# A change to a kernel

A Trainium2 kernel in raw Bass. Each change is traced through the code before it is run; then its result is given, and at the end why.

## The inputs

From the reference program:

~~~python
kernel_name = 'mk_hybrid_d1_jaxref_r8_55ced4'
~~~

The reference program's inputs, by name, type and shape:

~~~text
L0_attn_a_x: float32 [8, 256, 256]
L0_attn_a_nu_log: float32 [32]
L0_attn_a_theta_log: float32 [32]
L0_attn_a_B_re: float32 [32, 256]
L0_attn_a_B_im: float32 [32, 256]
L0_attn_a_C_re: float32 [256, 32]
L0_attn_a_C_im: float32 [256, 32]
L0_attn_a_D: float32 [256]
L0_attn_b_Wq: float32 [256, 256]
L0_attn_b_bq: float32 [256]
L0_attn_b_Wk: float32 [256, 256]
L0_attn_b_bk: float32 [256]
L0_attn_b_Wv: float32 [256, 256]
L0_attn_b_bv: float32 [256]
L0_attn_b_Wo: float32 [256, 256]
L0_attn_b_bo: float32 [256]
L0_ffn_W_up: float32 [1024, 256]
L0_ffn_W_gate: float32 [1024, 256]
L0_ffn_W_down: float32 [256, 1024]
~~~

## The kernel

This version passes the check below. Parts that the changes do not touch are left out, as marked.

~~~python
import concourse.bass as bass
from concourse import mybir
from contextlib import ExitStack
def hybrid_block_kernel(nc, x, nu, theta, b_re, b_im, c_re, c_im, dvec,
                        wq, bq, wk, bk, wv, bv, wo, bo, w_up, w_gate, w_down, out):
    F32, F16, BF16, I32 = mybir.dt.float32, mybir.dt.float16, mybir.dt.bfloat16, mybir.dt.int32
    ALU, ACT, AX = mybir.AluOpType, mybir.ActivationFunctionType, mybir.AxisListType
    P = 128
    B, T, D = x.shape
    TT = T // P
    KD = D // P
    FE = w_up.shape[1]
    NE = FE // P
    H = 16
    HD = D // H
# ... lines 16 to 18 left out
    NG = H // HG
# ... lines 20 to 32 left out
    with ctx:
        def sb(name, shape, dt):
            return ctx.enter_context(nc.sbuf_tensor(name, shape, dt))
        def sem(name):
            return ctx.enter_context(nc.semaphore(name))
        wu_q = sb("wu_q", [P, KD, FE], F16)
        wg_q = sb("wg_q", [P, KD, FE], F16)
        wd_q = sb("wd_q", [P, NE, D], F16)
        wq_s = sb("wq_s", [P, KD, D], F32)
        wk_s = sb("wk_s", [P, KD, D], F32)
        wv_s = sb("wv_s", [P, KD, D], F32)
        wo_s = sb("wo_s", [P, KD, D], F32)
# ... lines 45 to 47 left out
        bv_b = sb("bv_b", [P, D], F32)
        bo_b = sb("bo_b", [P, D], F32)
        d_b = sb("d_b", [P, D], F32)
        bu_w = sb("bu_w", [P, KD, 2, 4 * NST], F32)
        c_w = sb("c_w", [P, D], F32)
# ... lines 53 to 65 left out
        expo = sb("expo", [P, 2], F32)
        wsum = sb("wsum", [P, 4], F32)
        wscale = sb("wscale", [P, 4], F32)
        whalf = sb("whalf", [P, 2, 4], F32)
        k_tanh = sb("k_tanh", [P, 1], F32)
        k_down = sb("k_down", [P, 2], F32)
        w_f = [sb(f"w_f{m}", [P, KD * FE], F32) for m in range(3)]
        absw = sb("absw", [P, KD * FE], F32)
        below = sb("below", [P, KD * FE], F16)
        turn = sb("turn", [P, 3, T], F32)
        sin_t = sb("sin_t", [P, T], F32)
        cos_t = sb("cos_t", [P, T], F32)
# ... lines 78 to 84 stand in the diff
        xd = sb("xd", [P, TT, D], F32)
        h = [sb(f"h{n}", [P, TT, D], F32) for n in range(4)]
        stats = sb("stats", [P, 4, TT, 6], F32)
        mv = sb("mv", [P, 4, TT, 2], F32)
        vs = sb("vs", [P, 4, TT], F32)
        rstd = sb("rstd", [P, 4, TT], F32)
        hT = {n: sb(f"h{n}T", [P, KD, T], F32) for n in (0, 2)}
        hT_hi = {n: sb(f"h{n}T_hi", [P, KD, T], F16) for n in (1, 3)}
        hT_lo = {n: sb(f"h{n}T_lo", [P, KD, T], F16) for n in (1, 3)}
        rec = sb("rec", [P, 4, T], F32)
        rec_o = sb("rec_o", [P, T], F32)
        th = sb("th", [P, 3, T], F32)
        up1 = sb("up1", [P, 2, T], F32)
        hid = sb("hid", [P, 2, 2, T], F32)
        hid_hi = sb("hid_hi", [P, NE, T], F16)
        hid_lo = sb("hid_lo", [P, NE, T], F16)
# ... lines 101 to 113 left out
        o = sb("o", [P, TT, D], F32)
# ... lines 115 to 140 left out
        s_mv = [sem(f"moments{n}_ready") for n in range(4)]
# ... lines 142 to 145 left out
        s_hi = [sem(f"norm{n}T_copied") for n in range(4)]
# ... lines 147 to 154 left out
        s_ug = [sem(f"up_gate{f}_done") for f in range(2)]
        s_th = [sem(f"tanh{f}_done") for f in range(2)]
        s_up1 = [sem(f"gated_up{f}_ready") for f in range(2)]
        s_hid = [sem(f"hidden{f}_ready") for f in range(2)]
        s_hhi = [sem(f"hidden{f}_high_ready") for f in range(2)]
        s_hlo = [sem(f"hidden{f}_low_ready") for f in range(2)]
        s_dn = [sem(f"down{f}_done") for f in range(2)]
        s_res = [sem(f"ffn{f}_residual_ready") for f in range(2)]
        s_qk = sem("qk_done")
        s_v = sem("v_done")
        s_vr = sem("v_ready")
        s_qkb = sem("biased_qk_ready")
# ... lines 167 to 170 left out
        s_max = sem("max_done")
        s_mp = sem("max_part_steps")
        s_mt = sem("max_transposed")
        s_ms = sem("max_rows_ready")
        s_mr = sem("max_rows_in")
        s_lt = sem("logits_t_done")
        s_exp = sem("exp_done")
        s_msk = sem("masked")
        s_pv = sem("pv_done")
        s_uc = sem("heads_copied")
        s_ut = sem("heads_turned")
        s_rs = sem("row_sums_inverted")
# ... lines 183 to 189 stand in the diff
        s_out = sem("out_written")
        N2 = 2 * NG
        small = [
            (d_b[:, :], dvec.partition_broadcast(P)),
            (c_w[0:NST, :], c_re), (c_w[NST:2 * NST, :], c_im),
            (c_w[2 * NST:3 * NST, :], c_im), (c_w[3 * NST:4 * NST, :], c_re),
            (bq_c[:, :], bq), (bk_c[:, :], bk),
            (bv_b[:, :], bv.partition_broadcast(P)), (bo_b[:, :], bo.partition_broadcast(P)),
            (wq_s[:, :, :], wq.rearrange("(k p) o -> p k o", p=P)),
            (wk_s[:, :, :], wk.rearrange("(k p) o -> p k o", p=P)),
            (wv_s[:, :, :], wv.rearrange("(k p) o -> p k o", p=P)),
            (wo_s[:, :, :], wo.rearrange("(k p) o -> p k o", p=P)),
# ... lines 202 to 206 left out
        def settled(eng):
            eng.nop(nofuse=True)
        block = ctx.enter_context(nc.Block())
        @block.sync
        def _(sp):
            x_v = x.rearrange("b (t p) d -> b p t d", p=P)
            o_v = out.rearrange("b (t p) d -> b p t d", p=P)
            sp.dma_start(nu_c[:, :], nu).then_inc(s_nu, 16)
            sp.dma_start(th_c[:, :], theta).then_inc(s_nu, 16)
            sp.dma_start(xin[:, :, :], x_v[0]).then_inc(s_x, 16)
            for dst, src in small[:13]:
                sp.dma_start(dst, src).then_inc(s_w, 16)
            for m, w in enumerate((w_up, w_gate, w_down)):
                sp.dma_start(w_f[m][:, :].rearrange("p (k e) -> p k e", e=w.shape[1]),
                             w.rearrange("(k p) e -> p k e", p=P)).then_inc(s_wf[m], 16)
            for dst, src in small[13:]:
                sp.dma_start(dst, src).then_inc(s_w, 16)
            def load_x(q):
                sp.wait_ge(s_xd, q * TT)
                sp.wait_ge(s_h[0], q)
                sp.dma_start(xin[:, :, :], x_v[q]).then_inc(s_x, 16)
            def write_parts(q):
                sp.wait_ge(s_p2, q + 1)
                sp.dma_start(scratch.rearrange("a k p t -> p (a k) t"),
                             parts[:, :, :, :].rearrange("p a k t -> p (a k) t")).then_inc(s_sw, 16)
            def stacks(q):
                sp.wait_ge(s_sw, q * 16 + 16)
                for c in range(6):
                    for stack, part, base in ((q_st, Q_PART[c], 0), (k_st, K_PART[c], KD)):
                        sp.dma_start(stack[c * HD:(c + 1) * HD].rearrange("i (k g) t -> i k (g t)", k=KD),
                                     scratch[part, base:base + KD].rearrange("k (i g) t -> i k (g t)", g=HT)
                                     ).then_inc(s_st, 16)
            def max_rows(q):
                sp.wait_ge(s_ms, q + 1)
                for a in range(3):
                    sp.dma_start(q_st[CR + a:CR + a + 1], nmax_t[a * H:(a + 1) * H]).then_inc(s_mr, 16)
            def store(q):
                sp.wait_ge(s_res[1], q + 1)
                sp.dma_start(o_v[q], x4[:, :, :]).then_inc(s_out, 16)
            def trip(b, att=True, qkv=True, load=True, ffn=True):
                if load:
                    load_x(b + 3)
                if att:
# ... lines 250 to 265 stand in the diff
            with nc.sync.Fori(1, B - 3) as b:
                trip(b)
            for b in range(B - 3, B):
                trip(b, load=False, qkv=b + 1 < B)
            store(B - 1)
            sp.wait_ge(s_out, B * 16)
        @block.gpsimd
        def _(pool):
            g = nc.gpsimd
            n = [0]
            def link(ins):
                n[0] += 1
# ... lines 278 to 286 left out
            def norm_rstd(n_, q):
                pool.wait_ge(s_mv[n_], q + 1)
                settled(pool)
                g.tensor_scalar(vs[:, n_], mv[:, n_, :, 1], LN_EPS, NORM_SCALE[n_] ** -2,
                                ALU.add, ALU.mult).then_inc(s_vs[n_], 1)
                pool.wait_ge(s_vs[n_], q + 1)
                g.tensor_tensor(rstd[:, n_], vs[:, n_], expo[:, 0:1].to_broadcast([P, TT]),
                                ALU.pow).then_inc(s_rstd[n_], 1)
            def skip(q):
                pool.wait_ge(s_h[0], q + 1)
                for t in range(TT):
                    g.tensor_tensor(xd[:, t], h[0][:, t], d_b[:, :], ALU.mult).then_inc(s_dh, 1)
                for t in range(TT):
                    pool.wait_ge(s_dh, q * TT + t + 1)
                    g.tensor_tensor(xd[:, t], xd[:, t], xin[:, t], ALU.add).then_inc(s_xd, 1)
            def hidden_low(f, q, u):
# ... lines 303 to 320 stand in the diff
                for m, blocks in enumerate((v[:, 0:HG * T].rearrange("p (h q) -> p h q", h=HG)[:, :, 0:P],
                                            v[:, HG * T:SLOT].rearrange("p (h q) -> p h q", h=HG))):
                    pool.wait_ge(s_exp, q * N2 + 2 * k + m + 1)
                    settled(pool)
                    g.affine_select(out=blocks, in_=blocks, compare_op=ALU.is_ge, fill=0.0, base=0,
                                    pattern=[[0, HG], [1, P]], channel_multiplier=-1).then_inc(s_msk, 1)
            norm_rstd(0, 0)
            g.memset(ones[:, :], 1.0)
            g.memset(ident_b[:, :], 0.0)
            link(g.memset(causal[:, :], 0.0))
            g.affine_select(out=ident_b[:, :], in_=ident_b[:, :], compare_op=ALU.not_equal, fill=1.0, base=0,
                            pattern=[[-1, P]], channel_multiplier=1)
            g.affine_select(out=causal[:, :], in_=causal[:, :], compare_op=ALU.is_ge, fill=NEG, base=0,
                            pattern=[[-1, P]], channel_multiplier=1).then_inc(s_const, 1)
            pool.wait_ge(s_omg, 1)
            g.tensor_tensor(col[:, 5:6], col[:, 4:5], expo[:, 1:2], ALU.pow).then_inc(s_gam, 1)
            pool.wait_ge(s_w, 16 * len(small))
            skip(0)
            g.memset(v_s[:, :, :, :], 1.0)
            g.memset(k_st[:, :, :], 1.0).then_inc(s_const, 1)
            norm_rstd(1, 0)
            norm_rstd(0, 1)
# ... lines 343 to 377 stand in the diff
                trip(b)
            trip(B - 3, load=False)
            trip(B - 2, load=False, rec=False)
            trip(B - 1, load=False, rec=False, qkv=False)
            for u in range(NE // 2):
                hidden_low(1, B - 1, u)
        @block.scalar
        def _(act):
            a = nc.scalar
            def copy_hT(n, q):
                act.wait_ge(s_tr[n], q + 1)
                dst = hT[n] if n in hT else hT_hi[n]
                a.copy(dst[:, :, :], side[n][:, :].rearrange("p (k t) -> p k t", k=KD)).then_inc(s_hi[n], 1)
            def tanh(f, q, e):
                act.wait_ge(s_ug[f], q * NE + e + 1)
                if e >= 3:
                    act.wait_ge(s_up1[f], q * NE + e - 2)
                a.activation(th[:, e % 3], ffn_ps[e % 3][:, 0], ACT.Tanh, scale=k_tanh[:, 0:1]).then_inc(s_th[f], 1)
            def high(f, q, u):
                act.wait_ge(s_hid[f], q * NE + 2 * u + 2)
                a.copy(hid_hi[:, 2 * u:2 * u + 2], hid[:, u % 2]).then_inc(s_hhi[f], 1)
            def swiglu(f, q, es):
                for e in es:
                    tanh(f, q, e)
                    if e % 2 == 1 and e >= 3:
                        high(f, q, e // 2 - 1)
                if es[-1] == NE - 1:
                    high(f, q, NE // 2 - 1)
            def split_qk(q):
# ... lines 407 to 413 left out
                ins.then_inc(s_qkb, 1)
                act.wait_ge(s_qkb, q + 1)
# ... lines 416 to 422 left out
            def exp(q, k):
                if k >= 2:
                    act.wait_ge(s_pv, q * NG + k - 1)
                for m, (c0, c1, src) in enumerate((
                        (0, HG * T, att_ps[:, 0:2, :].rearrange("p a b -> p (a b)")),
                        (HG * T, SLOT, att_ps[:, 2, :]))):
                    act.wait_ge(s_lt, q * N2 + 2 * k + m + 1)
                    a.activation(pexp[:, k % 2, c0:c1], src, ACT.Exp).then_inc(s_exp, 1)
            def copy_heads(q, half):
                act.wait_ge(s_pv, q * NG + 2 * half + 2)
                a.copy(uT[:, half], att_side[:, :]).then_inc(s_uc, 1)
            def copy_oT(q):
                act.wait_ge(s_ot, q + 1)
                a.copy(oT[:, :, :], att_ps[:, 2, :].rearrange("p (k t) -> p k t", k=KD)).then_inc(s_oT, 1)
# ... lines 437 to 444 left out
            copy_hT(0, 0)
            for m in range(3):
                act.wait_ge(s_wf[m], 16)
                if m:
                    act.wait_ge(s_abs, m)
                a.activation(absw[:, :], w_f[m][:, :], ACT.Abs, accum_out=wsum[:, m:m + 1]).then_inc(s_abs, 1)
            act.wait_ge(s_w, 16 * len(small))
            a.activation(bq4[:, :], bq_c[:, :], ACT.Copy, scale=HD ** -0.5).then_inc(s_bq, 1)
            act.wait_ge(s_bq, 1)
            copy_hT(1, 0)
            act.wait_ge(s_tab, 1)
            swiglu(0, 0, range(NE))
            def trip(b, att=True, qkv=True, rec=True, ffn=True):
                if rec:
# ... lines 459 to 508 stand in the diff
                trip(b)
            trip(B - 2, rec=False)
            trip(B - 1, rec=False, qkv=False)
            copy_hT(3, B - 1)
            swiglu(1, B - 1, range(NE))
        @block.vector
        def _(dve):
            v = nc.vector
            n = [0]
            def link(ins):
                n[0] += 1
                ins.then_inc(s_prep, 1)
                dve.wait_ge(s_prep, n[0])
            def moments(m, q, src):
                for t in range(TT):
                    ins = v.bn_stats(stats[:, m, t], src[:, t])
                ins.then_inc(s_st0[m], 1)
                dve.wait_ge(s_st0[m], q + 1)
                settled(dve)
                for t in range(TT):
                    ins = v.bn_aggr(mv[:, m, t], stats[:, m, t])
                ins.then_inc(s_mv[m], 1)
            def normalise(m, q, src):
                dve.wait_ge(s_rstd[m], q + 1)
                for t in range(TT):
                    ins = v.tensor_scalar(h[m][:, t], src[:, t], mv[:, m, t, 0:1], rstd[:, m, t:t + 1],
                                          ALU.subtract, ALU.mult)
                ins.then_inc(s_h[m], 1)
            def low(m, q):
                dve.wait_ge(s_hi[m], q + 1)
                v.tensor_tensor(hT_lo[m][:, :, :], side[m][:, :].rearrange("p (k t) -> p k t", k=KD),
                                hT_hi[m][:, :, :], ALU.subtract).then_inc(s_lo[m], 1)
            def recurrence(q):
                dve.wait_ge(s_bu, q + 1)
                v.tensor_tensor(rec[:, 0], att_side[:, 0:T], rot_in[:, 0], ALU.mult)
                v.tensor_tensor(rec[:, 1], att_side[:, T:2 * T], rot_in[:, 1], ALU.mult).then_inc(s_rot, 1)
                dve.wait_ge(s_rot, q * 2 + 1)
                v.tensor_tensor(rec[:, 2], rec[:, 0], rec[:, 1], ALU.add).then_inc(s_rot, 1)
                dve.wait_ge(s_rot, q * 2 + 2)
                v.tensor_tensor_scan(rec[:, 3], decay[:, :], rec[:, 2], 0.0, ALU.mult, ALU.add).then_inc(s_rec, 1)
                dve.wait_ge(s_rec, q * 2 + 1)
                v.tensor_tensor(rec_o[:, :], rec[:, 3], rot_out[:, :], ALU.mult).then_inc(s_rec, 1)
            def residual1(q):
                dve.wait_ge(s_xd, q * TT + TT)
                dve.wait_ge(s_y, q + 1)
                v.tensor_tensor(x1[:, :, :].rearrange("p t d -> p (t d)"), att_side[:, :],
                                xd[:, :, :].rearrange("p t d -> p (t d)"), ALU.add).then_inc(s_x1, 1)
                dve.wait_ge(s_x1, q + 1)
            def hidden(f, q, es):
                for e in es:
                    dve.wait_ge(s_th[f], q * NE + e + 1)
                    if e >= 4 and e % 2 == 0:
                        dve.wait_ge(s_hlo[f], q * (NE // 2) + e // 2 - 1)
                    v.scalar_tensor_tensor(up1[:, e % 2], th[:, e % 3], 1.0, ffn_ps[e % 3][:, 0],
                                           ALU.add, ALU.mult).then_inc(s_up1[f], 1)
                    dve.wait_ge(s_up1[f], q * NE + e + 1)
                    v.scalar_tensor_tensor(hid[:, (e // 2) % 2, e % 2], up1[:, e % 2], KHID, ffn_ps[e % 3][:, 1],
                                           ALU.mult, ALU.mult).then_inc(s_hid[f], 1)
            def ffn_residual(f, q, src, dst):
                dve.wait_ge(s_dn[f], q + 1)
                v.scalar_tensor_tensor(dst[:, :, :].rearrange("p t d -> p (t d)"), ffn_side[:, :], k_down[:, 1:2],
                                       src[:, :, :].rearrange("p t d -> p (t d)"),
                                       ALU.mult, ALU.add).then_inc(s_res[f], 1)
            def take_v(q):
                dve.wait_ge(s_v, q + 1)
                for t in range(TT):
                    ins = v.tensor_tensor(v_s[:, t, :, 0:HD],
                                          att_ps[:, 2, t * D:(t + 1) * D].rearrange("p (h d) -> p h d", h=H),
                                          bv_b[:, :].rearrange("p (h d) -> p h d", h=H), ALU.add)
                ins.then_inc(s_vr, 1)
# ... lines 579 to 584 left out
            def row_max(q, g):
                hs = slice(g * HG, (g + 1) * HG)
                dve.wait_ge(s_s, q * N2 + 2 * g + 1)
                v.tensor_reduce(nmax[:, 1, hs], att_ps[:, 0:2, :].rearrange("p a (h k) -> p (a h) k", k=T), AX.X,
                                ALU.max, negate=True).then_inc(s_max, 1)
                dve.wait_ge(s_s, q * N2 + 2 * g + 2)
                v.tensor_reduce(nmax[:, 0, hs], att_ps[:, 2, :].rearrange("p (h k) -> p h k", k=P), AX.X,
                                ALU.max, negate=True).then_inc(s_max, 1)
            def max_parts(q):
                dve.wait_ge(s_max, q * N2 + N2)
# ... lines 595 to 611 left out
            def residual3(q):
                dve.wait_ge(s_wo, q + 1)
                dve.wait_ge(s_xbo, q + 1)
                v.tensor_tensor(x3[:, :, :].rearrange("p t d -> p (t d)"), att_side[:, :],
                                x2b[:, :, :].rearrange("p t d -> p (t d)"), ALU.add).then_inc(s_x3, 1)
                dve.wait_ge(s_x3, q + 1)
# ... lines 618 to 621 left out
            v.tensor_scalar(col[:, 2:3], col[:, 0:1], -1.0, -1.0, ALU.mult, ALU.add).then_inc(s_mag, 1)
            link(v.tensor_scalar(col[:, 6:7], col[:, 1:2], 0.15915494309189535, None, ALU.mult))
            link(v.tensor_scalar(col[:, 7:8], col[:, 6:7], ROUND, ROUND, ALU.add, ALU.subtract))
            link(v.tensor_tensor(col[:, 8:9], col[:, 6:7], col[:, 7:8], ALU.subtract))
            link(v.tensor_scalar(col[:, 9:10], col[:, 8:9], ROUND16, ROUND16, ALU.add, ALU.subtract))
# ... lines 627 to 629 left out
            link(v.tensor_scalar(turn[:, 1], turn[:, 0], ROUND, ROUND, ALU.add, ALU.subtract))
            link(v.tensor_tensor(turn[:, 2], turn[:, 0], turn[:, 1], ALU.subtract))
            link(v.scalar_tensor_tensor(turn[:, 1], steps[:, :], col[:, 10:11], turn[:, 2], ALU.mult, ALU.add))
            link(v.tensor_scalar(turn[:, 2], turn[:, 1], ROUND, ROUND, ALU.add, ALU.subtract))
            link(v.tensor_tensor(turn[:, 0], turn[:, 1], turn[:, 2], ALU.subtract))
            link(v.tensor_scalar(turn[:, 1], turn[:, 0], 0.25, None, ALU.add))
            link(v.tensor_scalar(turn[:, 2], turn[:, 1], ROUND, ROUND, ALU.add, ALU.subtract))
            v.tensor_tensor(turn[:, 1], turn[:, 1], turn[:, 2], ALU.subtract).then_inc(s_phase, 1)
            dve.wait_ge(s_x, 16)
            moments(0, 0, xin)
            dve.wait_ge(s_theta, 2)
            link(v.tensor_scalar(col[:, 11:12], col[:, 3:4], col[:, 3:4], -1.0, ALU.mult, ALU.mult))
            v.tensor_scalar(col[:, 4:5], col[:, 11:12], 1.0, 0.0, ALU.add, ALU.max).then_inc(s_omg, 1)
            v.tensor_scalar(decay[:, :], steps[:, :], 0.0, col[:, 3:4], ALU.mult, ALU.add)
            normalise(0, 0, xin)
# ... lines 645 to 651 left out
            def quantise(m, q):
                dve.wait_ge(s_tot, m + 1)
                link(v.tensor_scalar(wscale[:, m:m + 1], ffn_ps[m][:, 0, 0:1], 1.0 / (D * FE), Q_EPS,
                                     ALU.mult, ALU.add))
# ... lines 656 to 662 left out
            recurrence(0)
            residual1(0)
            moments(1, 0, x1)
            quantise(0, wu_q)
            quantise(1, wg_q)
            v.tensor_scalar(k_tanh[:, :], wscale[:, 0:1], 0.5 / UP, None, ALU.mult).then_inc(s_tab, 1)
            link(v.tensor_scalar(k_down[:, 0:1], wscale[:, 0:1], wscale[:, 1:2], 2.0, ALU.mult, ALU.mult))
            normalise(1, 0, x1)
            low(1, 0)
            hidden(0, 0, range(2))
            quantise(2, wd_q)
            link(v.tensor_scalar(k_down[:, 1:2], k_down[:, 0:1], wscale[:, 2:3], None, ALU.mult))
            dve.wait_ge(s_x, 32)
            moments(0, 1, xin)
# ... lines 677 to 756 stand in the diff
                trip(b)
            trip(B - 3, load=False)
            trip(B - 2, load=False, rec=False)
            trip(B - 1, load=False, rec=False, qkv=False)
            low(3, B - 1)
            hidden(1, B - 1, range(NE))
            dve.wait_ge(s_out, (B - 1) * 16)
            ffn_residual(1, B - 1, x3, x4)
        @block.tensor
        def _(pe):
            t_ = nc.tensor
            def transpose_norm(m, q):
# ... lines 769 to 774 left out
            def input_maps(q):
                pe.wait_ge(s_hi[0], q + 1)
                for m in range(2):
                    for c in range(KD):
                        ins = t_.matmul(att_side[:, m * T:(m + 1) * T], bu_w[:, c, m], hT[0][:, c],
                                        start=(c == 0), stop=(c == KD - 1))
                ins.then_inc(s_bu, 1)
            def output_map(q):
                pe.wait_ge(s_rec, q * 2 + 2)
                for t in range(TT):
                    ins = t_.matmul(att_side[:, t * D:(t + 1) * D], rec_o[:, t * P:(t + 1) * P], c_w[:, :],
                                    start=True, stop=True)
                ins.then_inc(s_y, 1)
            def up_gate(f, q, es):
                m = 2 * f + 1
                if es[0] == 0:
                    pe.wait_ge(s_hi[m], q + 1)
                    pe.wait_ge(s_lo[m], q + 1)
                for e in es:
                    if e >= 3:
                        pe.wait_ge(s_hid[f], q * NE + e - 2)
# ... lines 796 to 801 left out
            def down(f, q, t):
                for e in range(NE):
                    if t == 0 and e in (0, NE - 2):
                        pe.wait_ge(s_hlo[f], q * (NE // 2) + NE // 2 - (e == 0))
                    for part, src in enumerate((hid_hi, hid_lo)):
                        ins = t_.matmul(ffn_side[:, t * D:(t + 1) * D], src[:, e, t * P:(t + 1) * P], wd_q[:, e],
                                        start=(e == 0 and part == 0), stop=(e == NE - 1 and part == 1))
                if t == TT - 1:
                    ins.then_inc(s_dn[f], 1)
            def project_qk(q):
                pe.wait_ge(s_hi[2], q + 1)
                for m, w in ((0, wq_s), (1, wk_s)):
                    for t in range(KD):
                        for c in range(KD):
                            ins = t_.matmul(att_ps[:, m, t * T:(t + 1) * T], w[:, c, t * P:(t + 1) * P],
                                            hT[2][:, c], start=(c == 0), stop=(c == KD - 1))
                ins.then_inc(s_qk, 1)
            def project_v(q):
                for t in range(TT):
                    for c in range(KD):
                        ins = t_.matmul(att_ps[:, 2, t * D:(t + 1) * D], hT[2][:, c, t * P:(t + 1) * P],
                                        wv_s[:, c], start=(c == 0), stop=(c == KD - 1))
                ins.then_inc(s_v, 1)
            def scores(q, g):
                if g == 0:
                    pe.wait_ge(s_st, q * 192 + 192)
                    pe.wait_ge(s_vr, q + 1)
                else:
                    pe.wait_ge(s_max, q * N2 + 2 * g - 1)
# ... lines 831 to 839 left out
                if g:
                    pe.wait_ge(s_max, q * N2 + 2 * g)
# ... lines 842 to 849 left out
            def turn_max(q):
                pe.wait_ge(s_mp, q * 4 + 4)
                settled(pe)
                for t in range(TT):
                    ins = t_.transpose(att_side[0:3 * H, t * P // 2:(t + 1) * P // 2].bitcast(BF16),
                                       nmax_p[:, t].rearrange("p a h -> p (a h)"), ident_b[:, :])
                ins.then_inc(s_mt, 1)
            def logits_t(q, g):
                if g == 0:
                    pe.wait_ge(s_mr, q * 48 + 48)
                    pe.wait_ge(s_max, q * N2 + N2)
                else:
                    pe.wait_ge(s_exp, q * N2 + 2 * g - 1)
# ... lines 863 to 867 left out
                if g:
                    pe.wait_ge(s_exp, q * N2 + 2 * g)
# ... lines 870 to 874 left out
            def weigh_v(q, g):
                pe.wait_ge(s_msk, q * N2 + 2 * g + 2)
# ... lines 877 to 888 left out
            def turn_heads(q, half):
                pe.wait_ge(s_uc, q * 2 + half + 1)
                pe.wait_ge(s_exp, q * N2 + N2)
                for t in range(TT):
                    for g in range(2):
                        c0 = t * 2 * P + g * P
                        ins = t_.transpose(att_ps[:, half, c0:c0 + P],
                                           uT[:, half, g * T + t * P:g * T + (t + 1) * P], ident[:, :])
                ins.then_inc(s_ut, 1)
            def turn_back(q):
                pe.wait_ge(s_on, q * 2 + 2)
                for t in range(TT):
                    for c in range(KD):
                        ins = t_.transpose(att_ps[:, 2, c * T + t * P:c * T + (t + 1) * P],
                                           o[:, t, c * P:(c + 1) * P], ident[:, :])
                ins.then_inc(s_ot, 1)
            def project_out(q):
                pe.wait_ge(s_oT, q + 1)
                for t in range(TT):
                    for c in range(KD):
                        ins = t_.matmul(att_side[:, t * D:(t + 1) * D], oT[:, c, t * P:(t + 1) * P], wo_s[:, c],
                                        start=(c == 0), stop=(c == KD - 1))
                ins.then_inc(s_wo, 1)
            pe.wait_ge(s_const, 1)
            transpose_norm(0, 0)
            pe.wait_ge(s_w, 16 * len(small))
            input_maps(0)
            pe.wait_ge(s_const, 2)
            for m in range(3):
                pe.wait_ge(s_abs, m + 1)
                t_.matmul(ffn_ps[m][:, 0, 0:1], ones[:, :], wsum[:, m:m + 1], start=True, stop=True).then_inc(s_tot, 1)
            output_map(0)
            transpose_norm(1, 0)
            pe.wait_ge(s_quant, 2)
# ... lines 923 to 1042 stand in the diff
                trip(b)
            trip(B - 2, rec=False)
            trip(B - 1, rec=False, qkv=False)
            pe.wait_ge(s_res[1], B - 1)
            transpose_norm(3, B - 1)
            up_gate(1, B - 1, range(NE))
            down(1, B - 1, 0)
            down(1, B - 1, 1)
def kernel(**inputs):
    import numpy as np
    import concourse.bacc as bacc
    from concourse.bass_utils import run_bass_kernel_spmd
    a = {k.replace("L0_attn_a_", "a_").replace("L0_attn_b_", "b_").replace("L0_ffn_", "f_"): np.asarray(v)
# ... lines 1056 to 1077 left out
~~~

## The check

Each version is built for the chip and then run in the instruction-level simulator with its race detector on. The run must end, and the outputs must be finite and agree with the reference within bounds. A version can fail by a data race, a semaphore race, a deadlock, NaN or inf, wrong values, a read of memory that it has not written, or a refusal by the build. The simulator fills memory that was never written with NaN and refuses most reads of bytes that still belong to an earlier tile. The race detector takes semaphore waits and drains, with what follows from them, as order. Queue order serves between TensorE's matmuls and transposes, except in the row-tile case below; on another engine it does not order a compute instruction's write after an earlier compute instruction's read, whatever the distance. It also counts as data races, when nothing orders them, two engines on one PSUM bank and 32-partition quadrant, reads included; two matmuls from different row tiles of one tiling mode into one bank and quadrant; and two Pool instructions in which different Q7 cores both read or both write the same 16 partitions, the cores being counted from each operand's start partition. A wait on an engine's compute instruction covers its earlier compute instructions. Most reads of SBUF or PSUM bytes last written under another tensor's name are refused, padding included.

## Change 1, to the kernel above

~~~diff
--- before.py
+++ after.py
@@ -78,7 +78,6 @@
         xin = sb("xin", [P, TT, D], F32)
         x1 = sb("x1", [P, TT, D], F32)
         x2 = sb("x2", [P, TT, D], F32)
-        x2_held = sb("x2_held", [P, TT, D], F32)
         x2b = sb("x2b", [P, TT, D], F32)
         x3 = sb("x3", [P, TT, D], F32)
         x4 = sb("x4", [P, TT, D], F32)
@@ -183,7 +182,6 @@
         s_on = sem("heads_normalised")
         s_ot = sem("attention_turned_back")
         s_oT = sem("attention_ready")
-        s_x2h = sem("x2_copied")
         s_xbo = sem("bias_added")
         s_wo = sem("wo_done")
         s_x3 = sem("x3_ready")
@@ -250,16 +248,15 @@
                     max_rows(b)
                 if qkv:
                     write_parts(b + 1)
-                if ffn:
-                    store(b - 1)
                 if qkv:
                     if att:
                         sp.wait_ge(s_lt, b * N2 + N2)
                         settled(sp)
-                    if ffn:
-                        sp.wait_ge(s_out, b * 16)
+                    stacks(b + 1)
+                if ffn:
+                    store(b - 1)
+                    sp.wait_ge(s_out, b * 16)
                     settled(sp)
-                    stacks(b + 1)
             load_x(1)
             trip(-1, att=False, ffn=False)
             trip(0, ffn=False)
@@ -303,18 +300,12 @@
                 pool.wait_ge(s_hhi[f], q * (NE // 2) + u + 1)
                 g.tensor_tensor(hid_lo[:, 2 * u:2 * u + 2], hid[:, u % 2], hid_hi[:, 2 * u:2 * u + 2],
                                 ALU.subtract).then_inc(s_hlo[f], 1)
-            def hold(q):
+            def add_bias(q, first):
                 pool.wait_ge(s_res[0], q + 1)
-                if not isinstance(q, int) or q > 0:
-                    pool.wait_ge(s_xbo, q)
-                settled(pool)
-                g.tensor_copy(x2_held[:, :, :], x2[:, :, :]).then_inc(s_x2h, 1)
-            def add_bias(q, first):
-                pool.wait_ge(s_x2h, q + 1)
                 if not first:
                     pool.wait_ge(s_x3, q)
                 for t in range(TT):
-                    ins = g.tensor_tensor(x2b[:, t], x2_held[:, t], bo_b[:, :], ALU.add)
+                    ins = g.tensor_tensor(x2b[:, t], x2[:, t], bo_b[:, :], ALU.add)
                 ins.then_inc(s_xbo, 1)
             def mask(q, k):
                 v = pexp[:, k % 2]
@@ -343,35 +334,32 @@
             for u in range(NE // 2):
                 hidden_low(0, 0, u)
             def trip(b, att=True, qkv=True, rec=True, load=True, ffn=True):
+                if att:
+                    add_bias(b, first=not ffn)
+                if rec:
+                    skip(b + 2)
                 if qkv:
                     norm_rstd(2, b + 1)
                 if rec:
-                    skip(b + 2)
-                if att:
-                    add_bias(b, first=not ffn)
-                if ffn:
-                    hidden_low(1, b - 1, 0)
-                if rec:
                     norm_rstd(1, b + 2)
-                if qkv:
-                    hold(b + 1)
-                if ffn:
-                    hidden_low(1, b - 1, 1)
-                    hidden_low(1, b - 1, 2)
-                    hidden_low(1, b - 1, 3)
                 if att:
                     mask(b, 0)
                     mask(b, 1)
+                if ffn:
+                    hidden_low(1, b - 1, 0)
                 if load:
                     norm_rstd(0, b + 3)
                 if att:
                     mask(b, 2)
                     mask(b, 3)
+                if ffn:
+                    for u in range(1, NE // 2):
+                        hidden_low(1, b - 1, u)
+                if att:
+                    norm_rstd(3, b)
                 if rec:
                     for u in range(NE // 2):
                         hidden_low(0, b + 2, u)
-                if att:
-                    norm_rstd(3, b)
             trip(-1, att=False, ffn=False)
             trip(0, ffn=False)
             with nc.gpsimd.Fori(1, B - 3) as b:
@@ -459,50 +447,48 @@
                     copy_hT(0, b + 2)
                 if ffn:
                     copy_hT(3, b - 1)
-                    swiglu(1, b - 1, (0, 1, 2, 3))
                 if qkv:
                     copy_hT(2, b + 1)
-                if ffn:
-                    swiglu(1, b - 1, (4, 5))
-                if rec:
-                    copy_hT(1, b + 2)
-                if ffn:
-                    swiglu(1, b - 1, (6,))
                 if att:
                     max_turned(b)
-                if ffn:
-                    swiglu(1, b - 1, (7,))
                 if qkv:
                     split_qk(b + 1)
-                if rec:
-                    swiglu(0, b + 2, (0,))
+                if ffn:
+                    swiglu(1, b - 1, (0, 1))
                 if att:
                     exp(b, 0)
                 if qkv:
                     part1(b + 1)
+                if ffn:
+                    swiglu(1, b - 1, (2,))
                 if att:
                     exp(b, 1)
-                if rec:
-                    swiglu(0, b + 2, (1,))
+                if ffn:
+                    swiglu(1, b - 1, (3,))
                 if att:
                     exp(b, 2)
                     copy_heads(b, 0)
-                if rec:
-                    swiglu(0, b + 2, (2,))
+                if ffn:
+                    swiglu(1, b - 1, (4,))
                 if att:
                     exp(b, 3)
-                if rec:
+                if ffn:
+                    swiglu(1, b - 1, (5,))
+                if att:
+                    copy_heads(b, 1)
+                if ffn:
+                    swiglu(1, b - 1, (6,))
+                if rec:
+                    copy_hT(1, b + 2)
+                if ffn:
+                    swiglu(1, b - 1, (7,))
+                if att:
+                    copy_oT(b)
+                if rec:
+                    swiglu(0, b + 2, (0, 1, 2))
                     if ffn:
                         act.wait_ge(s_dn[1], b)
-                    swiglu(0, b + 2, (3,))
-                if att:
-                    copy_heads(b, 1)
-                if rec:
-                    swiglu(0, b + 2, (4, 5))
-                if att:
-                    copy_oT(b)
-                if rec:
-                    swiglu(0, b + 2, (6, 7))
+                    swiglu(0, b + 2, range(3, NE))
             trip(-1, att=False, ffn=False)
             trip(0, ffn=False)
             with nc.scalar.Fori(1, B - 2) as b:
@@ -677,80 +663,80 @@
             hidden(0, 0, (2, 3))
             normalise(0, 1, xin)
             hidden(0, 0, range(4, NE))
-            ffn_residual(0, 0, x1, x2)
             def trip(b, att=True, qkv=True, rec=True, load=True, ffn=True):
-                if ffn:
-                    low(3, b - 1)
-                if qkv:
+                if att:
+                    row_max(b, 0)
+                if rec:
+                    recurrence(b + 2)
+                if att:
+                    row_max(b, 1)
+                if qkv:
+                    if att:
+                        dve.wait_ge(s_xbo, b + 1)
+                    ffn_residual(0, b + 1, x1, x2)
                     dve.wait_ge(s_res[0], b + 2)
                     moments(2, b + 1, x2)
-                if rec:
-                    recurrence(b + 2)
+                if att:
+                    row_max(b, 2)
+                if rec:
+                    residual1(b + 2)
                 if qkv:
                     normalise(2, b + 1, x2)
-                if ffn:
-                    hidden(1, b - 1, (0, 1))
-                if att:
-                    row_max(b, 0)
-                if ffn:
-                    hidden(1, b - 1, (2,))
-                if rec:
-                    residual1(b + 2)
-                    moments(1, b + 2, x1)
-                if att:
-                    row_max(b, 1)
-                if ffn:
-                    hidden(1, b - 1, (3,))
-                if att:
-                    row_max(b, 2)
-                if rec:
-                    normalise(1, b + 2, x1)
-                if ffn:
-                    hidden(1, b - 1, (4,))
                 if att:
                     row_max(b, 3)
                     max_parts(b)
                 if ffn:
-                    hidden(1, b - 1, (5,))
-                if rec:
-                    low(1, b + 2)
-                if ffn:
-                    hidden(1, b - 1, (6, 7))
+                    low(3, b - 1)
+                if rec:
+                    moments(1, b + 2, x1)
+                if ffn:
+                    hidden(1, b - 1, (0, 1))
+                if rec:
+                    normalise(1, b + 2, x1)
                 if qkv:
                     rest1(b + 1)
-                if rec:
-                    if ffn:
-                        dve.wait_ge(s_hlo[1], b * (NE // 2))
-                    hidden(0, b + 2, (0,))
-                if ffn:
-                    ffn_residual(1, b - 1, x3, x4)
+                if ffn:
+                    hidden(1, b - 1, (2,))
                 if qkv:
                     part2(b + 1)
+                if ffn:
+                    hidden(1, b - 1, (3,))
                 if load:
                     dve.wait_ge(s_x, b * 16 + 64)
                     moments(0, b + 3, xin)
-                if rec:
-                    hidden(0, b + 2, (1,))
+                if ffn:
+                    hidden(1, b - 1, (4,))
                 if load:
                     normalise(0, b + 3, xin)
-                if rec:
-                    hidden(0, b + 2, (2, 3, 4))
+                if ffn:
+                    hidden(1, b - 1, (5, 6))
                 if att:
                     normalise_heads(b, 0)
                     normalise_heads(b, 1)
+                if rec:
+                    low(1, b + 2)
                 if qkv:
                     if att:
                         dve.wait_ge(s_pv, b * NG + NG)
                     take_v(b + 1)
-                if rec:
-                    hidden(0, b + 2, (5, 6, 7))
+                if ffn:
+                    hidden(1, b - 1, (7,))
+                if rec:
+                    if ffn:
+                        dve.wait_ge(s_hlo[1], b * (NE // 2) - 1)
+                    hidden(0, b + 2, (0, 1))
+                if ffn:
+                    ffn_residual(1, b - 1, x3, x4)
+                    dve.wait_ge(s_res[1], b)
                 if att:
                     residual3(b)
                     moments(3, b, x3)
+                if rec:
+                    hidden(0, b + 2, (2,))
+                if att:
                     normalise(3, b, x3)
                 if rec:
-                    dve.wait_ge(s_x2h, b + 2)
-                    ffn_residual(0, b + 2, x1, x2)
+                    hidden(0, b + 2, range(3, NE))
             trip(-1, att=False, ffn=False)
             trip(0, ffn=False)
             with nc.vector.Fori(1, B - 3) as b:
@@ -923,120 +909,108 @@
             up_gate(0, 0, range(2))
             pe.wait_ge(s_quant, 3)
             up_gate(0, 0, range(2, NE))
-            down(0, 0, 0)
-            down(0, 0, 1)
             pe.wait_ge(s_const, 3)
             def trip(b, att=True, qkv=True, rec=True, ffn=True):
-                if rec:
+                if att:
                     if ffn:
                         pe.wait_ge(s_x3, b)
+                if rec:
                     transpose_norm(0, b + 2)
+                if att:
+                    scores(b, 0)
+                if rec:
+                    input_maps(b + 2)
+                if qkv:
+                    down(0, b + 1, 0)
+                if att:
+                    scores(b, 1)
+                if qkv:
+                    down(0, b + 1, 1)
+                if att:
+                    scores(b, 2)
+                if rec:
+                    output_map(b + 2)
                 if ffn:
                     if qkv:
                         pe.wait_ge(s_res[0], b + 2)
                     else:
                         pe.wait_ge(s_res[1], b - 1)
                     transpose_norm(3, b - 1)
-                if rec:
-                    input_maps(b + 2)
-                if ffn:
-                    up_gate(1, b - 1, (0, 1))
-                if att:
-                    scores(b, 0)
-                if ffn:
-                    up_gate(1, b - 1, (2,))
-                if rec:
-                    output_map(b + 2)
-                if att:
-                    scores(b, 1)
-                if ffn:
-                    up_gate(1, b - 1, (3,))
-                if att:
-                    scores(b, 2)
+                if att:
+                    scores(b, 3)
                 if qkv:
                     if rec:
                         pe.wait_ge(s_x1, b + 3)
-                    else:
-                        pe.wait_ge(s_x3, b)
                     transpose_norm(2, b + 1)
+                if att:
+                    if qkv:
+                        pe.wait_ge(s_hi[2], b + 2)
+                    turn_max(b)
+                if qkv:
+                    if att:
+                        pe.wait_ge(s_max, b * N2 + N2)
+                    project_qk(b + 1)
+                if ffn:
+                    up_gate(1, b - 1, (0, 1))
+                if att:
+                    if qkv:
+                        pe.wait_ge(s_qkb, b + 2)
+                    logits_t(b, 0)
+                if ffn:
+                    up_gate(1, b - 1, (2,))
+                if att:
+                    logits_t(b, 1)
+                    weigh_v(b, 0)
+                if ffn:
+                    up_gate(1, b - 1, (3,))
+                if att:
+                    logits_t(b, 2)
+                    weigh_v(b, 1)
                 if ffn:
                     up_gate(1, b - 1, (4,))
                 if att:
-                    scores(b, 3)
+                    logits_t(b, 3)
+                    weigh_v(b, 2)
                 if ffn:
                     up_gate(1, b - 1, (5,))
+                if att:
+                    weigh_v(b, 3)
+                if ffn:
+                    up_gate(1, b - 1, (6,))
+                if att:
+                    turn_heads(b, 0)
+                    turn_heads(b, 1)
                 if rec:
                     if not ffn:
                         pe.wait_ge(s_res[0], b + 2)
                     transpose_norm(1, b + 2)
-                if ffn:
-                    up_gate(1, b - 1, (6,))
+                if qkv:
+                    project_v(b + 1)
+                if ffn:
+                    up_gate(1, b - 1, (7,))
                 if att:
                     if qkv:
-                        pe.wait_ge(s_hi[2], b + 2)
-                    else:
-                        pe.wait_ge(s_x3, b)
-                    turn_max(b)
-                if ffn:
-                    up_gate(1, b - 1, (7,))
-                if qkv:
-                    if att:
-                        pe.wait_ge(s_max, b * N2 + N2)
-                    project_qk(b + 1)
+                        pe.wait_ge(s_vr, b + 2)
+                    turn_back(b)
                 if rec:
                     if ffn:
-                        pe.wait_ge(s_hid[1], b * NE)
+                        pe.wait_ge(s_hid[1], b * NE - 1)
                     up_gate(0, b + 2, (0,))
                 if ffn:
                     if rec:
                         pe.wait_ge(s_hi[1], b + 3)
                         pe.wait_ge(s_lo[1], b + 3)
                     down(1, b - 1, 0)
-                if att:
-                    if qkv:
-                        pe.wait_ge(s_qkb, b + 2)
-                    logits_t(b, 0)
+                if rec:
+                    if ffn:
+                        pe.wait_ge(s_hid[1], b * NE)
+                    up_gate(0, b + 2, (1,))
                 if ffn:
                     down(1, b - 1, 1)
                 if att:
-                    logits_t(b, 1)
-                    weigh_v(b, 0)
-                if rec:
-                    up_gate(0, b + 2, (1,))
-                if att:
-                    logits_t(b, 2)
-                    weigh_v(b, 1)
-                if rec:
-                    up_gate(0, b + 2, (2,))
-                if att:
-                    logits_t(b, 3)
-                    weigh_v(b, 2)
-                if rec:
-                    up_gate(0, b + 2, (3,))
-                if att:
-                    weigh_v(b, 3)
-                if rec:
-                    up_gate(0, b + 2, (4,))
-                if att:
-                    turn_heads(b, 0)
-                    turn_heads(b, 1)
-                if qkv:
-                    project_v(b + 1)
-                if rec:
-                    up_gate(0, b + 2, (5,))
-                if att:
-                    if qkv:
-                        pe.wait_ge(s_vr, b + 2)
-                    turn_back(b)
-                if rec:
-                    up_gate(0, b + 2, (6, 7))
-                if att:
                     project_out(b)
                 if rec:
-                    if ffn:
-                        pe.wait_ge(s_res[1], b)
-                    down(0, b + 2, 0)
-                    down(0, b + 2, 1)
+                    up_gate(0, b + 2, range(2, NE))
             trip(-1, att=False, ffn=False)
             trip(0, ffn=False)
             with nc.tensor.Fori(1, B - 2) as b:
~~~

### Trace

1. Hunks in order.
- sb: `x2_held` removed.
- sem: `s_x2h` removed.
- SP trip: `stacks(b+1)` now precedes `store(b-1)`; the `s_out` wait follows the store (`q_st`, `k_st`, `scratch`, `x4`).
- Pool: `hold` removed; `add_bias` waits `s_res[0]` and reads `x2`.
- Pool trip reordered (`xd`, `hid_lo`, `pexp`, `rstd`).
- ACT trip reordered (`th`, `hid_hi`, `side`, `ffn_ps`).
- DVE: `ffn_residual(0)` moves to the head of the next trip; the `s_hlo[1]` count is lowered by 1.
- PE: `down(0)` moves to the head of the next trip; `s_hid[1]` waits are split; the tail wait on `s_res[1]` goes.

Constants: NE = 8 (`es` 0..7), TT = 2 (`down` t 0, 1), NG = 4, N2 = 8.

2. Is `x2` overwritten while Pool reads it? `add_bias(b)` waits `s_res[0] >= b+1`. The next write, `ffn_residual(0, b+1)`, follows `dve.wait_ge(s_xbo, b+1)`; trip 0 waits for 1, given by `add_bias(0)`. DVE's own read `normalise(2, b)` increments `s_h[2]`; later DVE waits cover it (in trips with `rec`, those on `s_rot`). `x2b` is rewritten after `s_x3 >= b`. Closed by the `s_xbo` wait.

3. `x1`: `ffn_residual(0, b+1)` reads it and `residual1(b+2)` writes it later in the trip. Between them stands `dve.wait_ge(s_res[0], b+2)`; trip -1 waits for 1, trip 0 for 2. Ordered.

4. `th` and `up1` from FFN 1 to FFN 0. `tanh(0, b+2, 0)` waits `s_ug[0]`, and `up_gate(0, e0)` follows `s_hid[1] >= 8b-1`, e0..e6 done. Slot 0 of `ffn_ps` and `th` last served e6. Slot 1 served e7: `up_gate(0, e1)` follows `s_hid[1] >= 8b`. Slot 2 served e5. `up1[:, 0]` is reached through the same chain. All closed.

5. `hid` from FFN 1 to FFN 0. `hidden(0, e0/e1)` writes `hid[:, 0]`, last holding u = 2 of FFN 1 with q = b-1. `hidden_low(1, b-1, 2)` raises `s_hlo[1]` to 4(b-1)+3 = 4b-1, the new count (trip 1: 3), and it waited on `high`. `hidden(0, e2)` writes `hid[:, 1]`, read by u = 3. It follows `ffn_residual(1)`, which waits `s_dn[1] >= b`, and `down(1)` waited `s_hlo[1] >= 4b` at e = 6. Ordered. `high(0, b+2, 0)` writes `hid_hi` after `act.wait_ge(s_dn[1], b)`.

6. FFN 0 to FFN 1, across the trip edge. `low(3, b-1)` and `hidden(1, b-1, 0)` follow `ffn_residual(0, b+1)`, which waits `s_dn[0] >= b+2`. That covers every `hidden_low(0, b+1)`. `up_gate(1, e0..2)` follows `pe.wait_ge(s_res[0], b+2)`, which covers `hidden(0, b+1, 7)`. `high(1, u0)` waits `s_hid[1]`, which comes after that residual. In trip B-1 the wait is `s_res[1] >= B-2`, which covers FFN 1 of the previous trip. Trips -1 and 0 have no FFN 1: `up_gate(0, b+2, 0)` follows `s_res[0] >= b+2` under `if not ffn`.

7. `ffn_side` and the removed `pe.wait_ge(s_res[1], b)`. `down(0, b+1, 0)` now writes at the head of trip b; the last reader is `ffn_residual(1, b-2)` in trip b-1. PE waits `s_x3 >= b` at the head, and `residual3(b-1)` is issued after `ffn_residual(1, b-2)` on DVE, so the wait covers it. Odd norms use `ffn_side` as the waits imply (the definition of `side` is left out). `transpose_norm(3, b-1)` follows `s_res[0] >= b+2`. `transpose_norm(1, b+2)` must follow `copy_hT(3)` and `low(3)`: `up_gate(1, e0)` waits `s_hi[3]` and `s_lo[3]`. `down(1, t0)` follows `s_hi[1]` and `s_lo[1] >= b+3`. In trip 0, `down(0, 1, 0)` needs `low(1, 1)` done, which `up_gate(0, 1, 0)` waited for.

8. `att_side` in PE order: `transpose_norm(0)` after `s_x3 >= b`; `input_maps` after `s_hi[0]`; `output_map` after `s_rec`; `transpose_norm(2)` after `s_x1 >= b+3`; `turn_max` after `s_hi[2]`. Without `rec` (trips B-2 and B-1) the dropped `s_x3` waits are replaced by the head wait. `weigh_v(b, 0)` follows `s_mr`. `project_out` follows `s_oT`, after `copy_heads(b, 1)` on ACT. In trip 0 the head has no `s_x3` wait; the last readers `residual1(1)` and `copy_hT(2, 0)` were waited for in trip -1.

9. `att_ps` at the head. `scores(b, 0)` writes banks 0 to 2 after `normalise_heads(b-1)` and `copy_oT(b-1)`; `turn_back` waited `s_on` and `project_out` waited `s_oT`. `s_vr` covers `take_v`. In trip 0 the other reader is `split_qk(0)`, which precedes `s_p2`, then `s_sw`, then `s_st`. `project_qk` follows `s_max`, `logits_t(0)` follows `s_qkb`, `project_v` follows `turn_heads` (`s_exp` = 8b+8), `turn_back` follows `s_vr`.

10. `x4` and `x3`. `ffn_residual(1, b-1)` writes `x4` in trip b, read by `store(b-2)` in SP trip b-1. SP waits `s_out >= 16(b-1)` at the end of that trip, then `max_rows(b)` raises `s_mr`, then `logits_t(b, 0)`, and in PE order `down(1, b-1)` raises `s_dn[1]`. Ordered. Trip 1: `store(0)` then `s_out >= 16`; one store is in flight at a time. `residual3(b)` writes `x3` after the new `dve.wait_ge(s_res[1], b)`.

11. Semaphore counts on SP. `load_x(b+4)` must not increment `s_x` before DVE's wait for 16b+64; it waits `s_h[0] >= b+4`, which follows that wait. `stacks(b+1)` keeps the `s_lt` wait, which also follows PE's `s_st` wait for q = b. `write_parts(b+2)` rewrites `scratch` after `s_p2`; `part2(b+2)` follows `row_max(b+1, 0)`, hence `s_st`. `parts` is rewritten by `split_qk(b+2)` after `project_qk`, also behind `scores(b+1)`.

12. `xd` and `xin`. `skip(b+2)` now precedes `norm_rstd(2)`. It writes `xd`, read by `residual1(b+1)`; `s_h[0] >= b+3` comes from `normalise(0, b+2)`, later in DVE trip b-1. In trip -1 `normalise(0, 1)` follows `residual1(0)`. `h[0]` is rewritten after `residual1`, which waits `s_xd`.

13. `hT_hi[1]`, `hT_lo[1]`, `hT[3]` parts: each copy waits a transpose issued after the earlier `up_gate` in PE queue order. Closed.

14. Deadlock, middle trip. DVE `row_max(0)`, `recurrence`, `row_max(1)`, `ffn_residual(0)` need PE `scores(0)`, `input_maps`, `scores(1)`, `down(0)`, issued in that order. `residual1` needs `output_map`, behind `scores(2)`, whose `s_max` needs are met. ACT `copy_hT(0, 3, 2)` match PE's transposes. `turn_max` needs `max_parts`, which waits only on `scores(3)`. Pool `norm_rstd(1)` needs `moments(1)` after `low(3)`, available. `mask(0)` needs `exp(0)` after `tanh` 0, 1. `hidden(1, e4)` needs `hidden_low(1, 0)`, after `mask(1)` and `high(u0)` at e3; `moments(0)` precedes e4, so `norm_rstd(0)` is reachable. `hidden(1, e6)` needs `hidden_low(1, 1)` after `mask(3)`, needing `exp(3)` and `logits_t(3)`, all ahead of PE's `up_gate(1, 5)`. ACT `tanh(6)` needs `s_up1` of e3 only. `up_gate(1, 6)` needs e3. `low(1)` needs `copy_hT(1)` after `tanh(6)`; `transpose_norm(1)` needs `turn_heads` only. `take_v`, then `hidden(1, 7)` with `up_gate(1, 7)` ahead of `turn_back`. `high(u2)` comes at e7, giving 4b-1. `copy_oT` precedes `tanh(0, 0)`, and `turn_back` precedes `up_gate(0, 0)`.

15. The tail. Pool `norm_rstd(3, b)` now precedes `hidden_low(0)`; it needs `moments(3)` after `project_out`, which stands before `up_gate(0, 2..7)`. DVE needs `hidden_low(0, u0)` only at e4, after `normalise(3)`. ACT `tanh(0, 2)` needs `up_gate(0, 2)` after `project_out`, and `s_dn[1]` is already raised. SP `stacks(b+1)` precedes a store that waits on nothing from SP. No cycle.

16. Weighing. No unordered pair, ambiguous count or cycle was found; bodies of `part1`, `rest1`, `part2`, `normalise_heads` are left out. The riskiest new access is the `x4` write against the previous store, closed by `sp.wait_ge(s_out, b * 16)` through `s_mr` and `s_dn[1]`. The forecast is a pass, a data race being the residual risk.

Verdict before the run: it passes the check (chance of passing: 77 in 100).

### Result

The version passed the check.

## Why change 1 passed

A near version failed with a data race:

~~~text
RaceCondition: Single-core race (core 0)
WRITE(x3) without proper synchronization with prior op READ(x3) which is DVE instruction #273, but this WRITE is only synchronized with DVE instructions through #271.
[cut]
~~~

From that version to this one:

~~~diff
--- before.py
+++ after.py
@@ -728,4 +728,5 @@
                 if ffn:
                     ffn_residual(1, b - 1, x3, x4)
+                    dve.wait_ge(s_res[1], b)
                 if att:
                     residual3(b)
~~~

The tightest place is the new DVE order in `trip`. The change puts `ffn_residual(1, b - 1, x3, x4)`, which reads `x3` as `src`, directly ahead of `residual3(b)`, which writes `x3`. Both run on VectorE, and the check's stated rule is that queue order on an engine other than TensorE does not order a write after an earlier read.

The waits inside `residual3` do not cover that read: `s_wo` comes from `project_out(b)`, and none of PE's printed waits ahead of it reaches `ffn_residual(1, b - 1)`; `s_xbo` comes from Pool's `add_bias(b)` at the head of the trip. The line that closes it is `dve.wait_ge(s_res[1], b)`. `ffn_residual(1, q)` raises `s_res[1]` to q + 1, so q = b - 1 gives b, and in trip 1 the wait is for 1.

The near version lacks only that line. Its message reports a WRITE(x3) synchronized with DVE instructions through #271 against a READ(x3) at #273; `residual3` is the only printed writer of `x3`, and the gap of two fits `ffn_residual(1)` as the reader: without the line, the last VectorE instruction waited for is the `up1` step of `hidden(0, b + 2, 1)`, followed by its `hid` step and then `ffn_residual(1)`. Before the change, in trips with `load`, `moments(0, b + 3, xin)` stood between the two, and its wait on `s_st0` covered the earlier read. The Trainium skill, "VectorE: DVE Perf Modes", measures stale data for a same-engine read after a write; the write after a read here is not run on a chip.

The trace in hindsight. Step 10 decided it: `residual3(b)` writes `x3` after the new `dve.wait_ge(s_res[1], b)`. Step 16 ranked the `x4` write as riskiest; the near run points to `x3`.

Step 14 is false in "`max_parts`, which waits only on `scores(3)`": its printed wait is `s_max >= q * N2 + N2`, raised by `row_max`, and on DVE it also stands behind `residual1` and `normalise(2)`. Step 14 also has no support for "`transpose_norm(1)` needs `turn_heads` only": the body of `transpose_norm`, with its waits, is left out. Step 15 is false in "a store that waits on nothing from SP": `s_res[1] >= b` comes through `s_dn[1]` and `logits_t(b, 0)`, which waits on `s_mr` from SP's `max_rows(b)`; there is no cycle because `max_rows(b)` is issued earlier in the same trip.

Steps 7 and 8 inferred `side` from waits; steps 8, 9 and 11 leaned on the left-out bodies of `weigh_v`, `normalise_heads`, `split_qk`, `part1` and `part2`. The pass settles those doubts for the simulator's race detector.

To carry over. When a reschedule of a raw Bass pipeline brings a VectorE read of a buffer and the next VectorE write of it together, check that a semaphore wait covering the reader, or an explicit drain, stands between them, since the waits that covered it in the old order may have moved away.
